# A change to a kernel

A Trainium2 kernel in raw Bass. Each change is traced through the code before it is run; then its result is given, and at the end why.

## The inputs

From the reference program:

~~~python
kernel_name = 'mk_adj_resnorm_d2_adj_r2_5c8205'
~~~

The reference program's inputs, by name, type and shape:

~~~text
x: float32 [2048, 256]
adj: int32 [2048, 2048]
nodemask: int32 [2048]
L0_gnn_h_target: float32 [2048, 256]
L0_gnn_ln1_scale: float32 [256]
L0_gnn_ln1_bias: float32 [256]
L0_gnn_Wq: float32 [256, 256]
L0_gnn_bq: float32 [256]
L0_gnn_Wk: float32 [256, 256]
L0_gnn_bk: float32 [256]
L0_gnn_Wv: float32 [256, 256]
L0_gnn_bv: float32 [256]
L0_gnn_Wo: float32 [256, 256]
L0_gnn_bo: float32 [256]
L0_gnn_ln2_scale: float32 [256]
L0_gnn_ln2_bias: float32 [256]
L0_gnn_W1: float32 [256, 1024]
L0_gnn_W2: float32 [1024, 256]
L1_gnn_W_w: float32 [256, 256]
L1_gnn_W_b: float32 [256]
L1_gnn_a: float32 [64, 1]
~~~

## The kernel

This version passes the check below. Parts that the changes do not touch are left out, as marked.

~~~python
import concourse.bass as bass
from concourse import mybir
from contextlib import ExitStack
P = 128
N = 2048
D = 256
H = 8
HD = D // H
NT = N // P
NC = D // P
FF = 4 * D
NF = FF // P
VW = HD + 1
PAIRS = NT // 2
NU = NT * NT
NV = NU + 6
NS = 2 * H
EPS = 1e-5
NEG = -1e30
EMPTY = -1e29
SLOPE = 0.2
AR = 4
def build(nc, ln1_sc, ln1_bc, bqc_d, Wbc, x, h_target, adj_s, nodemask, ln1_s, ln1_b, Wq, Wk, bk, Wv, bv, Wo, bo,
          ln2_s, ln2_b, W1, W2, Ww, WwT, Wb, att_a, out):
    f32, bf16, i32 = mybir.dt.float32, mybir.dt.bfloat16, mybir.dt.int32
    ALU, ACT, AX = mybir.AluOpType, mybir.ActivationFunctionType, mybir.AxisListType
    ds = bass.ds
    with ExitStack() as ctx:
        def sb(name, shape, dt=f32):
            return ctx.enter_context(nc.sbuf_tensor(name, shape, dt))
        def pb(name, shape):
            return ctx.enter_context(nc.psum_tensor(name, shape, f32))
        def sem(name):
            return ctx.enter_context(nc.semaphore(name))
        xs = sb("xs", [P, NT, D])
        ht = sb("ht", [P, NT, D])
        krows = sb("krows", [P, NT, D])
        vrows = sb("vrows", [P, NT, H * VW])
        qT = sb("qT", [P, NT, NC, P])
        macc = sb("macc", [P, NT, H])
        vmean = sb("vmean", [P, D])
        k_dram = [nc.dram_tensor(f"k_dram{l}", (N, D), f32).ap() for l in range(2)]
        v_dram = [nc.dram_tensor(f"v_dram{l}", (N, H * VW), f32).ap() for l in range(2)]
# ... lines 44 to 70 left out
        before = sb("before", [P, P], bf16)
        nhalf = sb("nhalf", [P, 2 * NT])
# ... lines 73 to 83 left out
        stats = sb("stats", [P, 4, 6])
        mv = sb("mv", [P, 2 * NT, 2])
        mv4 = sb("mv4", [P, 4, 2])
        ve = sb("ve", [P, 2 * NT])
        rstd = sb("rstd", [P, 2 * NT])
# ... lines 89 to 122 left out
        ctx = whole
        Oacc = sb("Oacc", [P, NT, H * VW])
        ctx = ExitStack()
        urow = [sb(f"urow{r}", [P, 2], i32) for r in range(2)]
# ... lines 127 to 134 left out
        Z = [sb(f"Z{r}", [P, H * P]) for r in range(2)]
        Y = sb("Y", [P, H * P])
        Pr = [sb(f"Pr{r}", [P, H * P]) for r in range(2)]
        PTs = [sb(f"PTs{r}", [P, H * P]) for r in range(2)]
        mu = sb("mu", [P, H])
        old = [sb(f"old{r}", [P, H]) for r in range(2)]
        dm = [sb(f"dm{r}", [P, H]) for r in range(2)]
        ea = [sb(f"ea{r}", [P, H]) for r in range(2)]
        ctx.close()
        ctx = ExitStack()
        e8 = sb("e8", [P, NT, H])
        w8 = sb("w8", [P, NT, H])
        l8 = sb("l8", [P, NT, H])
        ctxr = sb("ctxr", [P, 2, D])
        tmpr = sb("tmpr", [P, 2, D])
        z = sb("z", [P, 2, D])
        y = sb("y", [P, 2, D])
        yx = sb("yx", [P, 2, D])
        ctxT = sb("ctxT", [P, 2, NC, P])
        yT = sb("yT", [P, NC, 2, P])
        h1 = sb("h1", [P, NF, 2 * P])
        x1s = sb("x1s", [P, 2, D])
        x1T = sb("x1T", [P, 2, NC, P])
        qrow = sb("qrow", [P, 2, D])
        ctx.close()
        ctx = whole
# ... lines 161 to 166 left out
        adj_ld = [sem(f"adj_ld{r}") for r in range(AR)]
        adj_used, consts, dconsts, waug = sem("adj_used"), sem("consts"), sem("dconsts"), sem("waug")
        ve_ready, rstd_ready = sem("ve_ready"), sem("rstd_ready")
        xn_ready, xn_used, ht_done = sem("xn_ready"), sem("xn_used"), sem("ht_done")
        tx_ready, hT_ready, hT_used = sem("tx_ready"), sem("hT_ready"), sem("hT_used")
# ... lines 172 to 179 left out
        carrier = sem("carrier")
        out_done = sem("out_done")
        S = []
        for l in range(2):
            S.append({n: sem(f"{n}_{l}") for n in (
                "k_got0", "k_got1", "v_got0", "v_got1", "m_got0", "m_got1", "q_got0", "q_got1",
                "listed", "vlisted", "mask_ready", "kt_ready", "kt_done", "s_ready", "s_free",
                "y_ready", "z_ready", "exp_done", "ea_done", "pt_ready", "pt_done",
                "pv_done", "merged", "q_clear")})
        M = [{n: sem(f"{n}_m{l}") for n in (
            "w8_ready", "ctx_ready", "ctxT_ready", "ctxT_done", "wo_ready", "ve_ready",
            "rstd_ready", "y_ready", "yT_ready", "yT_done", "h1_ready", "h1_done", "ff_ready",
            "yx_ready", "x1_ready", "x1T_ready", "x1T_done", "h_ready", "h_done",
            "qrT_ready", "qT_done", "neg_ready", "exp_ready", "out_ready")} for l in range(2)]
        block = ctx.enter_context(nc.Block())
        def meet(e, k):
            e.drain().then_inc(phase, 1)
            e.wait_ge(phase, 5 * k)
        def load4(engine, table, p, top):
            return nc.values_load_multi_w_load_instructions(
                table[0:1, ds(p, 1), :].rearrange("o p f -> o (p f)"), engines=[engine], min_val=0,
                max_val=top)[1]
        def wait_alone(e, semaphore, value):
            e.wait_ge(semaphore, value)
            e.sem_inc(carrier, 1)
        def heads(ap, w):
            return ap.rearrange("p (h w) -> p h w", w=w)
        def values(ap):
            return heads(ap, VW)[:, :, 0:HD]
        def store_rows(g, l, j, n):
            g.dma_start(k_dram[l].rearrange("(p a) w -> p a w", a=NT)[:, ds(j, n), :],
                        krows[:, ds(j, n), :]).then_inc(kv_stored[l], 16)
            g.dma_start(v_dram[l].rearrange("(p a) w -> p a w", a=NT)[:, ds(j, n), :],
                        vrows[:, ds(j, n), :]).then_inc(kv_stored[l], 16)
        SMALL = 16 * 15
        def sync_attention(sp, l):
            s = S[l]
            np_ = sp.value_load(npair[0:1, 0:1], min_val=1, max_val=NU // 2)
            def bring(u, r, j):
                sp.wait_ge(s["s_ready"], u + 1)
                for a in range(4):
                    rows = slice(HD * a, HD * a + HD)
                    sp.dma_start(qz[r][rows, a:H:4, :],
                                 qT[rows, ds(j, 1), :, :].rearrange("p o c t -> p (o c) t")
                                 ).then_inc(s[f"q_got{r}"], 16)
            sp.wait_ge(s["q_clear"], 1)
            tiles = load4(mybir.EngineType.SP, tile4, 0, NT - 1)
            bring(0, 0, tiles[2])
            bring(1, 1, tiles[3])
            with sp.Fori(0, np_) as p:
                tiles = load4(mybir.EngineType.SP, tile4, p + 1, NT - 1)
                bring(p * 2 + 2, 0, tiles[2])
                bring(p * 2 + 3, 1, tiles[3])
            for r in range(2):
                wait_alone(sp, s[f"q_got{r}"], (np_ + 1) * 64)
        @block.sync
        def _(sp):
            sp.dma_start(xs[:, :, :], x.rearrange("(p a) d -> p a d", a=NT)).then_inc(ld_x, 16)
            sp.dma_start(ht[:, :, :], h_target.rearrange("(p a) d -> p a d", a=NT)).then_inc(ld_h, 16)
            adj_v = adj_s.rearrange("(p i j) a -> p i (j a)", i=NT, j=NT)
            for r in range(AR):
                sp.dma_start(adjb[r][:, :], adj_v[:, r, :]).then_inc(adj_ld[r], 16)
            with sp.Fori(1, NT // AR) as it:
                for r in range(AR):
                    sp.wait_ge(adj_used, it * AR + (r + 1 - AR))
                    sp.dma_start(adjb[r][:, :], adj_v[:, ds(it * AR + r, 1), :].rearrange(
                        "p i n -> p (i n)")).then_inc(adj_ld[r], 16)
            meet(sp, 1)
            sync_attention(sp, 0)
            meet(sp, 2)
            with sp.Fori(0, PAIRS) as i:
                sp.wait_ge(M[0]["h_done"], i * 2 + 2)
                store_rows(sp, 1, i * 2, 2)
            sp.wait_ge(kv_stored[1], 32 * PAIRS)
            meet(sp, 3)
            sync_attention(sp, 1)
            meet(sp, 4)
            sp.wait_ge(out_done, 16 * NT // 2)
        def pool_attention(g, l):
            s = S[l]
            np_ = g.value_load(npair[0:1, 0:1], min_val=1, max_val=NU // 2)
            def sources(u, r, c):
                wait_alone(g, s["mask_ready"], u + 1)
                wait_alone(g, s["kt_ready"], u + 1)
                g.tensor_copy(urow[r][:, 0:1], srow[:, ds(c, 1)])
                g.tensor_copy(uinv[r][:, :], invalid[:, ds(c, 1)])
                g.tensor_copy(urow[r][:, 1:2], mrow[:, ds(c, 1)]).then_inc(s["listed"], 1)
                wait_alone(g, s["listed"], u + 1)
                g.indirect_dma_start(Mg[r][:, :], None, adj_s,
                                     bass.IndirectOffsetOnAxis(ap=urow[r][:, 1:2], axis=0)
                                     ).then_inc(s[f"m_got{r}"], 16)
                g.indirect_dma_start(Kg[r][:, :], None, k_dram[l],
                                     bass.IndirectOffsetOnAxis(ap=urow[r][:, 0:1], axis=0)
                                     ).then_inc(s[f"k_got{r}"], 16)
            def gather_values(r):
                g.indirect_dma_start(Vg[r][:, :], None, v_dram[l],
                                     bass.IndirectOffsetOnAxis(ap=vrow[r][:, 0:1], axis=0)
                                     ).then_inc(s[f"v_got{r}"], 16)
            def source_values(u, r, c):
                wait_alone(g, s["pv_done"], u + 1)
                g.tensor_copy(vrow[r][:, 0:1], srow[:, ds(c, 1)]).then_inc(s["vlisted"], 1)
                wait_alone(g, s["vlisted"], u + 2)
                gather_values(r)
            for r in range(2):
                last = g.memset(qz[r][:, :, :], 0.0)
            last.then_inc(s["q_clear"], 1)
            g.memset(PTs[1][:, :], 0.0)
            g.memset(vrow[1][:, :], 0).then_inc(s["vlisted"], 1)
            wait_alone(g, s["vlisted"], 1)
            gather_values(1)
            first = g.value_load(npair[0:1, 3:4], min_val=0, max_val=NU)
            sources(0, 0, first)
            columns = load4(mybir.EngineType.Pool, col4, 0, NU)
            sources(1, 1, columns[0])
            source_values(0, 0, first)
            sources(2, 0, columns[1])
            third = g.value_load(npair[0:1, 1:2], min_val=0, max_val=NU)
            sources(3, 1, third)
            with g.Fori(0, np_) as p:
                columns = load4(mybir.EngineType.Pool, col4, p, NU)
                sources(p * 2 + 4, 0, columns[2])
                source_values(p * 2 + 1, 1, columns[0])
                sources(p * 2 + 5, 1, columns[3])
                source_values(p * 2 + 2, 0, columns[1])
            for n in ("m_got", "k_got"):
                for r in range(2):
                    wait_alone(g, s[f"{n}{r}"], (np_ + 2) * 16)
            for r in range(2):
                wait_alone(g, s[f"v_got{r}"], (np_ + 1) * 16)
        @block.gpsimd
        def _(g):
# ... lines 311 to 327 left out
            g.drain()
            g.affine_select(out=identf[:, :], in_=identf[:, :], compare_op=ALU.not_equal, fill=1.0,
                            base=0, pattern=[[-1, P]], channel_multiplier=1)
            g.affine_select(out=before[:, :], in_=before[:, :], compare_op=ALU.is_ge, fill=0.0,
                            base=-1, pattern=[[1, P]], channel_multiplier=-1)
            g.drain().then_inc(consts, 1)
            g.wait_ge(ve_ready, 1)
            g.tensor_tensor(rstd[:, :], ve[:, :], nhalf[:, :], ALU.pow).then_inc(rstd_ready, 1)
            g.wait_ge(ld_small, SMALL)
            g.drain().then_inc(ht_done, 2)
            g.tensor_tensor(bobc[:, :], bobc[:, :], b1bc[:, :], ALU.add)
            g.drain()
            with g.Fori(0, NT // AR) as it:
                for k in range(AR):
                    j = it * AR + k
                    row = ht[:, ds(j, 1), :].rearrange("p o d -> p (o d)")
                    g.wait_ge(xn_ready, j + 1)
                    g.tensor_tensor(row, xn[k % 2][:, 1, :], s1bc[:, :], ALU.mult)
                    g.drain().then_inc(ht_done, 1)
                    g.tensor_tensor(row, row, bobc[:, :], ALU.add)
                wait_alone(g, kv_done, it * AR + (AR + 2))
                store_rows(g, 0, it * AR, AR)
            g.wait_ge(kv_stored[0], 32 * NT // AR)
            meet(g, 1)
            pool_attention(g, 0)
            meet(g, 2)
            g.memset(krows[:, :, :], 0.0)
            g.memset(qrow[:, :, :], 0.0)
            g.drain()
            g.memset(krows[:, :, 0:D:HD], 1.0)
            g.memset(qrow[:, :, 1:D:HD], 1.0)
            g.drain().then_inc(consts, 1)
            m = M[0]
            def average(i):
                for k in range(2):
                    mine = Oacc[:, ds(i * 2 + k, 1), :].rearrange("p o w -> p (o w)")
                    g.tensor_tensor(heads(ctxr[:, k, :], HD), values(mine),
                                    w8[:, ds(i * 2 + k, 1), :].rearrange("p o h -> p (o h)")
                                    .unsqueeze(2).broadcast_to([P, H, HD]), ALU.mult)
                    g.tensor_tensor(heads(tmpr[:, k, :], HD), heads(vmean[:, :], HD),
                                    e8[:, ds(i * 2 + k, 1), :].rearrange("p o h -> p (o h)")
                                    .unsqueeze(2).broadcast_to([P, H, HD]), ALU.mult)
                g.drain()
                g.tensor_tensor(ctxr[:, :, :], ctxr[:, :, :], tmpr[:, :, :], ALU.add
                                ).then_inc(m["ctx_ready"], 1)
            def rsqrt(count):
                g.wait_ge(m["ve_ready"], count)
                g.tensor_tensor(rstd[:, 0:2], ve[:, 0:2], nhalf[:, 0:2], ALU.pow
                                ).then_inc(m["rstd_ready"], 1)
            def residual(i):
                g.wait_ge(m["y_ready"], i + 1)
                g.tensor_tensor(yx[:, :, :], y[:, :, :], xs[:, ds(i * 2, 2), :], ALU.add
                                ).then_inc(m["yx_ready"], 1)
            g.wait_ge(m["w8_ready"], 1)
            average(0)
            rsqrt(1)
            average(1)
            residual(0)
            rsqrt(2)
            with g.Fori(1, PAIRS - 1) as i:
                rsqrt(i * 2 + 1)
                average(i + 1)
                residual(i)
                rsqrt(i * 2 + 2)
            rsqrt(PAIRS * 2 - 1)
            residual(PAIRS - 1)
            rsqrt(PAIRS * 2)
            meet(g, 3)
            pool_attention(g, 1)
            meet(g, 4)
            m = M[1]
            with g.Fori(0, NT // 2) as it:
                g.wait_ge(m["ve_ready"], it + 1)
                g.tensor_tensor(rstd[:, 0:2], ve[:, 0:2], nhalf[:, 0:2], ALU.pow
                                ).then_inc(m["rstd_ready"], 1)
                wait_alone(g, m["out_ready"], it + 1)
                g.dma_start(out.rearrange("(p a) d -> p a d", a=NT)[:, ds(it * 2, 2), :],
                            ht[:, ds(it * 2, 2), :]).then_inc(out_done, 16)
        def bcast(ap):
            return ap.partition_broadcast(P)
        def act_attention(act, l):
            s = S[l]
            np_ = act.value_load(npair[0:1, 0:1], min_val=1, max_val=NU // 2)
            act.drain().then_inc(s["kt_done"], 1)
            act.drain().then_inc(s["exp_done"], 2)
            act.drain().then_inc(s["ea_done"], 1)
            act.drain().then_inc(s["pt_done"], 1)
            act.preload_act_table(ACT.Exp)
            def keys(u, r):
                act.wait_ge(s["kt_ready"], u + 3)
                act.wait_ge(s["s_ready"], u + 1)
                act.activation(KTs[r][:, :], pKT[:, 0:D], ACT.Copy).then_inc(s["kt_done"], 1)
            def slope(u, r):
                act.wait_ge(s["s_ready"], u + 3)
                act.wait_ge(s["s_free"], u + 2)
                act.activation(Y[:, :], pS[r][:, :], ACT.Copy, scale=SLOPE).then_inc(s["y_ready"], 1)
            def weights(u, r):
                act.wait_ge(s["z_ready"], u + 3)
                act.wait_ge(s["pt_ready"], u + 1)
                act.activation(Pr[r][:, :], Z[r][:, :], ACT.Exp).then_inc(s["exp_done"], 1)
                act.activation(ea[r][:, :], dm[r][:, :], ACT.Exp).then_inc(s["ea_done"], 1)
            def transposed(u, r):
                act.wait_ge(s["pt_ready"], u + 3)
                act.wait_ge(s["pv_done"], u + 1)
                act.activation(PTs[r][:, :], pPT[:, :], ACT.Copy).then_inc(s["pt_done"], 1)
            keys(0, 0)
            keys(1, 1)
            if l == 1:
                slope(0, 0)
                slope(1, 1)
            keys(2, 0)
            with act.Fori(0, np_) as p:
                for r in range(2):
                    u = p * 2 + r
                    weights(u, r)
                    if l == 1:
                        slope(u + 2, r)
                    transposed(u, r)
                    keys(u + 3, 1 - r)
        @block.scalar
        def _(act):
            def small(dst, src):
                act.dma_start(dst, src).then_inc(ld_small, 16)
            for c in range(NC):
                rows = slice(P * c, P * c + P)
# ... lines 453 to 479 left out
            with act.Fori(0, NT // 2) as it:
                def scale(j, r):
                    act.wait_ge(tx_ready, j + 1)
                    act.wait_ge(hT_used, j + 1)
                    for i in range(2):
                        for c in range(NC):
                            last = act.activation(
                                hT[r][:, i, c, :], pS[r][:, (2 * i + c) * P:(2 * i + c + 1) * P],
                                ACT.Identity, bias=b1c[:, c:c + 1], scale=s1c[:, c:c + 1])
                    last.then_inc(hT_ready, 1)
                def queries(j, r):
                    act.wait_ge(qp_ready, j + 1)
                    for c in range(NC):
                        last = act.activation(
                            qT[:, ds(j, 1), c, :].rearrange("p o t -> p (o t)"),
                            (pKT, pO)[r][:, c * P:(c + 1) * P],
                            ACT.Identity, bias=bqc[:, c:c + 1], scale=float(HD) ** -0.5)
                    last.then_inc(q_done, 1)
# ... lines 498 to 505 left out
            act.preload_act_table(ACT.Gelu_apprx_tanh)
            def turned(i, src, dst, ready, done):
                act.wait_ge(m[ready], i + 1)
                act.activation(dst, src, ACT.Copy).then_inc(m[done], 1)
            def turned_ctx(i):
                turned(i, pS[0][:, 0:512], ctxT[:, :, :, :].rearrange("p k c t -> p (k c t)"),
                       "ctxT_ready", "ctxT_done")
            def turned_y(i):
                turned(i, pS[1][:, 0:512], yT[:, :, :, :].rearrange("p c k t -> p (c k t)"),
                       "yT_ready", "yT_done")
            def turned_x1(i):
                act.wait_ge(m["x1_ready"], i + 1)
                act.activation(xs[:, ds(i * 2, 2), :], x1s[:, :, :], ACT.Copy)
                turned(i, pKT[:, :], x1T[:, :, :, :].rearrange("p k c t -> p (k c t)"),
                       "x1T_ready", "x1T_done")
            def turned_q(i):
                turned(i, pKT[:, :], qT[:, ds(i * 2, 2), :, :].rearrange("p k c t -> p (k c t)"),
                       "qrT_ready", "qT_done")
            def gelu(i):
                for f in range(NF // 2):
                    act.wait_ge(m["h1_ready"], i * (NF // 2) + (f + 1))
                    act.activation(h1[:, 2 * f:2 * f + 2, :].rearrange("p f t -> p (f t)"),
                                   (pS[1][:, 512:1024], pPT[:, 0:512])[f % 2],
                                   ACT.Gelu_apprx_tanh).then_inc(m["h1_done"], 1)
            act.drain().then_inc(m["qT_done"], 1)
            turned_ctx(0)
            turned_y(0)
            gelu(0)
            turned_ctx(1)
            turned_y(1)
            with act.Fori(1, PAIRS - 1) as i:
                gelu(i)
                turned_x1(i - 1)
                turned_ctx(i + 1)
                turned_y(i + 1)
                turned_q(i - 1)
            gelu(PAIRS - 1)
            turned_x1(PAIRS - 2)
            turned_q(PAIRS - 2)
            turned_x1(PAIRS - 1)
            turned_q(PAIRS - 1)
            meet(act, 3)
            act_attention(act, 1)
            meet(act, 4)
            m = M[1]
            with act.Fori(0, NT // 2) as it:
                act.wait_ge(m["neg_ready"], it + 1)
                act.activation(tmpr[:, :, :], tmpr[:, :, :], ACT.Exp).then_inc(m["exp_ready"], 1)
        def vector_attention(v, l):
            s = S[l]
            np_ = v.value_load(npair[0:1, 0:1], min_val=1, max_val=NU // 2)
            v.memset(macc[:, :, :], NEG)
            v.memset(Oacc[:, :, :], 0.0)
            for r in range(2):
                v.memset(ea[r][:, :], 1.0)
            v.memset(pO[:, 0:H * VW], 0.0)
            v.drain().then_inc(s["mask_ready"], 2)
            v.drain().then_inc(s["s_free"], 2)
            v.drain().then_inc(s["z_ready"], 2)
            def per_tile(a, j):
                return a[:, ds(j, 1), :].rearrange("p o w -> p (o w)")
            def mask(u, r, half):
                v.wait_ge(s[f"m_got{r}"], half * 16 + 16)
                v.wait_ge(s["s_ready"], u + 1)
                v.tensor_scalar(Mb[r][:, :], Mg[r][:, :], 0.0, uinv[r][:, 0:1], ALU.is_equal, ALU.max
                                ).then_inc(s["mask_ready"], 1)
            def leak(u, r):
                v.wait_ge(s["y_ready"], u + 1)
                v.wait_ge(s["exp_done"], u + 1)
                v.tensor_tensor(Z[r][:, :], pS[r][:, :], Y[:, :], ALU.max).then_inc(s["s_free"], 1)
            def add(u, j):
                mine = per_tile(Oacc, j)
                v.wait_ge(s["pv_done"], u + 3)
                v.tensor_tensor(mine, mine, pO[:, 0:H * VW], ALU.add).then_inc(s["merged"], 1)
            def rescale(u, r, j):
                mine = per_tile(Oacc, j)
                v.wait_ge(s["ea_done"], u + 2)
                v.tensor_tensor(heads(mine, VW), heads(mine, VW),
                                ea[r][:, :].unsqueeze(2).broadcast_to([P, H, VW]), ALU.mult)
            def step(u, r, tiles):
# ... lines 586 to 596 left out
                v.tensor_tensor(heads(Z[r][:, :], P), heads(scores[:, :], P),
                                kept.unsqueeze(2).broadcast_to([P, H, P]), ALU.subtract
                                ).then_inc(s["z_ready"], 1)
                add(u - 2, tiles[0])
# ... lines 601 to 604 left out
            if l == 1:
                leak(0, 0)
            with v.Fori(0, np_) as p:
                tiles = load4(mybir.EngineType.DVE, tile4, p, NT - 1)
                for r in range(2):
# ... lines 610 to 615 left out
                v.drain()
                add(np_ * 2 + (r - 2), tiles[r])
        def averaging_weights(v, ready):
            sums = Oacc[:, :, :].rearrange("p j (h w) -> p j h w", w=VW)[:, :, :, HD]
            v.tensor_scalar(e8[:, :, :], macc[:, :, :], EMPTY, None, ALU.is_lt)
            v.drain()
            v.tensor_tensor(l8[:, :, :], e8[:, :, :], sums, ALU.add)
            v.tensor_scalar(w8[:, :, :], e8[:, :, :], -1.0, 1.0, ALU.mult, ALU.add)
            v.drain()
            v.reciprocal(l8[:, :, :], l8[:, :, :])
            v.drain()
            v.tensor_tensor(w8[:, :, :], w8[:, :, :], l8[:, :, :], ALU.mult).then_inc(ready, 1)
        def averages(v, j0, dst):
            for k in range(2):
                j = ds(j0 + k, 1)
                v.tensor_tensor(heads(dst[:, k, :], HD),
                                values(Oacc[:, j, :].rearrange("p o w -> p (o w)")),
                                w8[:, j, :].rearrange("p o h -> p (o h)").unsqueeze(2)
                                .broadcast_to([P, H, HD]), ALU.mult)
                v.tensor_tensor(heads(tmpr[:, k, :], HD), heads(vmean[:, :], HD),
                                e8[:, j, :].rearrange("p o h -> p (o h)").unsqueeze(2)
                                .broadcast_to([P, H, HD]), ALU.mult)
            v.drain()
            v.tensor_tensor(dst[:, :, :], dst[:, :, :], tmpr[:, :, :], ALU.add)
            v.drain()
        def statistics(v, rows, ready):
            v.drain()
            for k in range(2):
                v.bn_stats(stats[:, k, :], rows[:, k, :])
            v.drain()
            for k in range(2):
                v.bn_aggr(mv[:, k, :], stats[:, k, :])
            v.drain()
            v.tensor_scalar(ve[:, 0:2], mv[:, 0:2, 1], EPS, None, ALU.add).then_inc(ready, 1)
        def between(v):
            m = M[0]
            def norm2(i, count):
                v.wait_ge(m["wo_ready"], i + 1)
                v.tensor_tensor(z[:, :, :], pS[0][:, 512:1024].rearrange("p (k d) -> p k d", k=2),
                                ht[:, ds(i * 2, 2), :], ALU.add)
                statistics(v, z, m["ve_ready"])
                v.wait_ge(m["rstd_ready"], count)
                for k in range(2):
                    v.tensor_scalar(y[:, k, :], z[:, k, :], mv[:, k, 0:1], rstd[:, k:k + 1],
                                    ALU.subtract, ALU.mult)
                v.drain()
                for k in range(2):
                    v.scalar_tensor_tensor(y[:, k, :], y[:, k, :], tm[:, ds(i * 2 + k, 1)],
                                           s2bc[:, :], ALU.mult, ALU.mult)
                v.drain()
                for k in range(2):
                    v.scalar_tensor_tensor(y[:, k, :], b2bc[:, :], tm[:, ds(i * 2 + k, 1)],
                                           y[:, k, :], ALU.mult, ALU.add)
                v.drain().then_inc(m["y_ready"], 1)
            def norm3(i, count):
                v.wait_ge(m["yx_ready"], i + 1)
                v.wait_ge(m["ff_ready"], i + 1)
                v.tensor_tensor(z[:, :, :], pPT[:, 512:1024].rearrange("p (k d) -> p k d", k=2),
                                yx[:, :, :], ALU.add)
                statistics(v, z, m["ve_ready"])
                v.wait_ge(m["rstd_ready"], count)
                for k in range(2):
                    v.tensor_scalar(x1s[:, k, :], z[:, k, :], mv[:, k, 0:1], rstd[:, k:k + 1],
                                    ALU.subtract, ALU.mult)
                v.drain().then_inc(m["x1_ready"], 1)
            def values_scores(i):
                for k in range(2):
                    v.wait_ge(m["h_ready"], i * 2 + (k + 1))
                    j, h = i * 2 + k, (pO, pS[1])[k]
                    v.tensor_tensor(values(vrows[:, ds(j, 1), :].rearrange("p o d -> p (o d)")),
                                    heads(h[:, 0:D], HD), heads(bh[:, 0:D], HD), ALU.add)
                    v.tensor_tensor(qrow[:, k, 0:D:HD], h[:, D:D + H], bh[:, D:D + H], ALU.add)
                    v.tensor_tensor(krows[:, ds(j, 1), 1:D:HD].rearrange("p o h -> p (o h)"),
                                    h[:, D + H:D + NS], bh[:, D + H:D + NS], ALU.add)
                    v.drain().then_inc(m["h_done"], 1)
            averaging_weights(v, m["w8_ready"])
            v.wait_ge(ld_late, 16 * 7)
            v.wait_ge(consts, 2)
            norm2(0, 1)
            norm2(1, 2)
            with v.Fori(1, PAIRS - 1) as i:
                norm3(i - 1, i * 2 + 1)
                values_scores(i - 1)
                norm2(i + 1, i * 2 + 2)
            norm3(PAIRS - 2, PAIRS * 2 - 1)
            values_scores(PAIRS - 2)
            norm3(PAIRS - 1, PAIRS * 2)
            values_scores(PAIRS - 1)
            v.wait_ge(vm_ready, 2)
            v.tensor_copy(vmean[:, :], pS[0][:, 0:D])
        def ending(v):
            m = M[1]
            averaging_weights(v, m["w8_ready"])
            v.drain()
            with v.Fori(0, NT // 2) as it:
                j0 = it * 2
                averages(v, j0, ctxr)
                v.tensor_scalar(tmpr[:, :, :], ctxr[:, :, :], 0.0, None, ALU.min
                                ).then_inc(m["neg_ready"], 1)
                v.scalar_tensor_tensor(y[:, :, :].rearrange("p k d -> p (k d)"),
                                       ctxr[:, :, :].rearrange("p k d -> p (k d)"), 0.0,
                                       xs[:, ds(j0, 2), :].rearrange("p k d -> p (k d)"),
                                       ALU.max, ALU.add)
                v.drain()
                v.wait_ge(m["exp_ready"], it + 1)
                v.scalar_tensor_tensor(y[:, :, :].rearrange("p k d -> p (k d)"),
                                       tmpr[:, :, :].rearrange("p k d -> p (k d)"), -1.0,
                                       y[:, :, :].rearrange("p k d -> p (k d)"), ALU.add, ALU.add)
                statistics(v, y, m["ve_ready"])
                v.wait_ge(m["rstd_ready"], it + 1)
                for k in range(2):
                    v.tensor_scalar(ht[:, ds(j0 + k, 1), :].rearrange("p o d -> p (o d)"), y[:, k, :],
                                    mv[:, k, 0:1], rstd[:, k:k + 1], ALU.subtract, ALU.mult)
                v.drain().then_inc(m["out_ready"], 1)
        @block.vector
        def _(v):
            v.wait_ge(ld_x, 16)
            v.wait_ge(ld_h, 16)
            with v.Fori(0, NT // 2) as it:
                for k in range(2):
                    for i, src in enumerate((xs, ht)):
                        v.bn_stats(stats[:, 2 * k + i, :],
                                   src[:, ds(it * 2 + k, 1), :].rearrange("p o d -> p (o d)"))
                v.drain()
                for k in range(4):
                    v.bn_aggr(mv4[:, k, :], stats[:, k, :])
                v.drain()
                v.tensor_copy(mv[:, ds(it * 4, 4), :], mv4[:, :, :])
            v.drain()
            v.tensor_scalar(ve[:, :], mv[:, :, 1], EPS, None, ALU.add).then_inc(ve_ready, 1)
            v.wait_ge(ld_small, SMALL)
            v.tensor_scalar(tm[:, :], nmi[:, :], 1.0, None, ALU.is_equal)
            v.tensor_scalar(bqc[:, :], bqc[:, :], float(HD) ** -0.5, None, ALU.mult)
            v.wait_ge(consts, 1)
            v.tensor_copy(identb[:, :], identf[:, :])
            v.tensor_scalar(negi[:, :, :], identf[:, :].unsqueeze(1).broadcast_to([P, 4, P]), NEG,
                            None, ALU.mult)
            for c in range(NC):
                for q in range(4):
                    rows = slice(HD * q, HD * q + HD)
                    for i in range(2):
                        h = i * H + 4 * c + q
                        v.tensor_copy(ablk[rows, c, h:h + 1], acol[rows, i:i + 1])
            v.tensor_copy(bhm[:, :, :], bhc[:, :].unsqueeze(2).broadcast_to([P, NC, P]))
            v.drain().then_inc(dconsts, 1)
            v.drain().then_inc(kv_done, 2)
            v.wait_ge(rstd_ready, 1)
            with v.Fori(0, NT // AR) as it:
                def normalise(j, r):
                    v.wait_ge(xn_used, j + 1)
                    v.wait_ge(ht_done, j + 1)
                    for i, src in enumerate((xs, ht)):
                        last = v.tensor_scalar(
                            xn[r][:, i, :], src[:, ds(j, 1), :].rearrange("p o d -> p (o d)"),
                            mv[:, ds(j * 2 + i, 1), 0:1].rearrange("p o d -> p (o d)"),
                            rstd[:, ds(j * 2 + i, 1)], ALU.subtract, ALU.mult)
                    last.then_inc(xn_ready, 1)
                def edges(j, k):
                    v.wait_ge(adj_ld[k], it * 16 + 16)
                    v.tensor_reduce(anyf[:, ds(j * NT, NT)],
                                    adjb[k][:, :].rearrange("p (j a) -> p j a", a=P), AX.X, ALU.max,
                                    apply_absolute_value=True).then_inc(adj_used, 1)
                def keys_values(j, r):
                    v.wait_ge(kvp_ready, j + 1)
                    kvp = pPT[:, 512 * r:512 * r + 512]
                    v.scalar_tensor_tensor(krows[:, ds(j, 1), :].rearrange("p o d -> p (o d)"),
                                           kvp[:, 0:D], tm[:, ds(j, 1)], bkv[:, 0:D],
                                           ALU.mult, ALU.add)
                    v.scalar_tensor_tensor(values(vrows[:, ds(j, 1), :].rearrange("p o d -> p (o d)")),
                                           heads(kvp[:, D:2 * D], HD), tm[:, ds(j, 1)],
                                           heads(bkv[:, D:2 * D], HD),
                                           ALU.mult, ALU.add).then_inc(kv_done, 1)
                for half in range(AR // 2):
                    pair = [(it * AR + (2 * half + r), r) for r in range(2)]
# ... lines 790 to 795 left out
            v.drain()
            v.tensor_scalar(any16[:, :], anyf[:, :], 0.0, None, ALU.is_gt).then_inc(any_ready, 1)
            v.wait_ge(pos_ready, 1)
            v.scalar_tensor_tensor(place[:, :], pS[0][:, 512:512 + NU], 1.0, any16[:, :],
# ... lines 800 to 897 left out
        def mean_values(pe):
            for j in range(NT):
                last = pe.matmul(heads(pS[0][:, 0:D], HD), onesm[:, :], values(vrows[:, j, :]),
                                 start=(j == 0), stop=(j == NT - 1))
            last.then_inc(vm_ready, 1)
# ... lines 903 to 909 left out
            def turn_keys(u, r, half):
                pe.wait_ge(s[f"k_got{r}"], half * 16 + 16)
                pe.wait_ge(s["kt_done"], u + 1)
                for c in range(NC):
                    last = pe.transpose(pKT[:, c * P:(c + 1) * P], Kg[r][:, c * P:(c + 1) * P],
                                        identf[:, :])
                last.then_inc(s["kt_ready"], 1)
# ... lines 917 to 930 left out
            def turn_weights(u, r):
                pe.wait_ge(s["exp_done"], u + 3)
                pe.wait_ge(s["pt_done"], u + 1)
                for h in range(H):
                    last = pe.transpose(pPT[:, h * P:(h + 1) * P], Pr[r][:, h * P:(h + 1) * P],
                                        identf[:, :])
                last.then_inc(s["pt_ready"], 1)
            def weigh(u, r, half):
                pe.wait_ge(s["pt_done"], u + 2)
                pe.wait_ge(s[f"v_got{r}"], half * 16 + 16)
                pe.wait_ge(s["merged"], u + 2)
                for h in range(H):
                    last = pe.matmul(pO[:, h * VW:(h + 1) * VW], PTs[r][:, h * P:(h + 1) * P],
                                     Vg[r][:, h * VW:(h + 1) * VW], start=True, stop=True)
                last.then_inc(s["pv_done"], 1)
# ... lines 946 to 958 left out
        def dense(pe):
            m = M[0]
            def turn(dst, rows, order, ready):
                for b, (k, c) in enumerate(order):
                    last = pe.transpose(dst[:, b * P:(b + 1) * P], rows[:, k, c * P:(c + 1) * P],
                                        identf[:, :])
                last.then_inc(ready, 1)
            by_tile = [(k, c) for k in range(2) for c in range(NC)]
            by_chunk = [(k, c) for c in range(NC) for k in range(2)]
            def project_out(i):
                pe.wait_ge(m["ctx_ready"], i + 1)
                turn(pS[0], ctxr, by_tile, m["ctxT_ready"])
                pe.wait_ge(m["ctxT_done"], i + 1)
                for k in range(2):
                    for c in range(NC):
                        last = pe.matmul(pS[0][:, 512 + D * k:512 + D * (k + 1)], ctxT[:, k, c, :],
                                         wo[:, c, :], start=(c == 0), stop=(c == NC - 1))
                last.then_inc(m["wo_ready"], 1)
            def turn_y(i):
                pe.wait_ge(m["y_ready"], i + 1)
                turn(pS[1], y, by_chunk, m["yT_ready"])
            def widen(i):
                pe.wait_ge(m["yT_done"], i + 1)
                for f in range(NF):
                    if f % 2 == 0 and f >= 4:
                        pe.wait_ge(m["h1_done"], i * (NF // 2) + (f // 2 - 1))
                    bank = (pS[1][:, 512:1024], pPT[:, 0:512])[(f // 2) % 2]
                    for c in range(NC):
                        last = pe.matmul(bank[:, (f % 2) * 2 * P:(f % 2 + 1) * 2 * P],
                                         w1[:, c, f * P:(f + 1) * P],
                                         yT[:, c, :, :].rearrange("p k t -> p (k t)"),
                                         start=(c == 0), stop=(c == NC - 1))
                    if f % 2:
                        last.then_inc(m["h1_ready"], 1)
            def narrow(i):
                pe.wait_ge(m["h1_done"], i * (NF // 2) + NF // 2)
                for k in range(2):
                    for f in range(NF):
                        last = pe.matmul(pPT[:, 512 + D * k:512 + D * (k + 1)],
                                         h1[:, f, k * P:(k + 1) * P], w2[:, f, :],
                                         start=(f == 0), stop=(f == NF - 1))
                last.then_inc(m["ff_ready"], 1)
            def project_values(i):
                pe.wait_ge(m["x1_ready"], i + 1)
                pe.wait_ge(m["qT_done"], i + 1)
                turn(pKT, x1s, by_tile, m["x1T_ready"])
                pe.wait_ge(m["x1T_done"], i + 1)
                for k in range(2):
                    for c in range(NC):
                        last = pe.matmul((pO, pS[1])[k][:, 0:D + NS], x1T[:, k, c, :], wwT[:, c, :],
                                         start=(c == 0), stop=(c == NC - 1))
                    last.then_inc(m["h_ready"], 1)
            def turn_queries(i):
                pe.wait_ge(m["h_done"], i * 2 + 2)
                turn(pKT, qrow, by_tile, m["qrT_ready"])
            project_out(0)
            turn_y(0)
            widen(0)
            project_out(1)
            narrow(0)
            turn_y(1)
            with pe.Fori(1, PAIRS - 1) as i:
                widen(i)
                project_values(i - 1)
                project_out(i + 1)
                narrow(i)
                pe.wait_ge(m["h_done"], i * 2)
                turn_y(i + 1)
                turn_queries(i - 1)
            widen(PAIRS - 1)
            project_values(PAIRS - 2)
            narrow(PAIRS - 1)
            turn_queries(PAIRS - 2)
            project_values(PAIRS - 1)
            turn_queries(PAIRS - 1)
            pe.wait_ge(m["qT_done"], PAIRS + 1)
            mean_values(pe)
        @block.tensor
        def _(pe):
            pe.drain().then_inc(xn_used, 2)
            pe.drain().then_inc(hT_used, 2)
            pe.wait_ge(consts, 1)
            pe.wait_ge(ld_w, 16 * 6)
            with pe.Fori(0, NT // 2) as it:
                def turn(j, r):
                    pe.wait_ge(xn_ready, j + 1)
                    pe.wait_ge(hT_ready, j + 1)
                    for i in range(2):
                        for c in range(NC):
                            last = pe.transpose(pS[r][:, (2 * i + c) * P:(2 * i + c + 1) * P],
                                                xn[r][:, i, c * P:(c + 1) * P], identf[:, :])
                    last.then_inc(tx_ready, 1)
                    pe.drain().then_inc(xn_used, 1)
# ... lines 1052 to 1118 left out
def kernel(x, adj, nodemask, L0_gnn_h_target, L0_gnn_ln1_scale, L0_gnn_ln1_bias, L0_gnn_Wq,
# ... lines 1120 to 1125 left out
    def by_chunk(a, width):
        return np.asarray(a).reshape(-1, width).T
# ... lines 1128 to 1139 left out
    args = {k: nc.dram_tensor(f"in_{k}", a.shape, mybir.dt.from_np(a.dtype),
                              kind="ExternalInput").ap() for k, a in host.items()}
    args["out"] = nc.dram_tensor("out_0", (N, D), mybir.dt.float32, kind="ExternalOutput").ap()
# ... lines 1143 to 1146 left out
~~~

## The check

Each version is built for the chip and then run in the instruction-level simulator with its race detector on. The run must end, and the outputs must be finite and agree with the reference within bounds. A version can fail by a data race, a semaphore race, a deadlock, NaN or inf, wrong values, a read of memory that it has not written, or a refusal by the build. The simulator fills memory that was never written with NaN and refuses most reads of bytes that still belong to an earlier tile.

## Change 1, to the kernel above

~~~diff
--- before.py
+++ after.py
@@ -145,6 +145,8 @@
         e8 = sb("e8", [P, NT, H])
         w8 = sb("w8", [P, NT, H])
         l8 = sb("l8", [P, NT, H])
+        negmean = sb("negmean", [P, NT])
+        shift = sb("shift", [P, NT])
         ctxr = sb("ctxr", [P, 2, D])
         tmpr = sb("tmpr", [P, 2, D])
         z = sb("z", [P, 2, D])
@@ -190,7 +192,7 @@
             "w8_ready", "ctx_ready", "ctxT_ready", "ctxT_done", "wo_ready", "ve_ready",
             "rstd_ready", "y_ready", "yT_ready", "yT_done", "h1_ready", "h1_done", "ff_ready",
             "yx_ready", "x1_ready", "x1T_ready", "x1T_done", "h_ready", "h_done",
-            "qrT_ready", "qT_done", "neg_ready", "exp_ready", "out_ready")} for l in range(2)]
+            "qrT_ready", "qT_done", "mean_ready", "c_ready", "relu_done", "exp_ready", "out_ready")} for l in range(2)]
         block = ctx.enter_context(nc.Block())
         def meet(e, k):
             e.drain().then_inc(phase, 1)
@@ -211,6 +213,8 @@
                         krows[:, ds(j, n), :]).then_inc(kv_stored[l], 16)
             g.dma_start(v_dram[l].rearrange("(p a) w -> p a w", a=NT)[:, ds(j, n), :],
                         vrows[:, ds(j, n), :]).then_inc(kv_stored[l], 16)
+        def mean_part(j):
+            return qT[:, ds(j, 1), :, :].rearrange("p o c t -> p (o c t)")
         SMALL = 16 * 15
         def sync_attention(sp, l):
             s = S[l]
@@ -254,7 +258,11 @@
             meet(sp, 3)
             sync_attention(sp, 1)
             meet(sp, 4)
-            sp.wait_ge(out_done, 16 * NT // 2)
+            with sp.Fori(0, PAIRS) as i:
+                sp.wait_ge(M[1]["out_ready"], i + 1)
+                sp.dma_start(out.rearrange("(p a) d -> p a d", a=NT)[:, ds(i * 2, 2), :],
+                             krows[:, ds(i * 2, 2), :]).then_inc(out_done, 16)
+            sp.wait_ge(out_done, 16 * PAIRS)
         def pool_attention(g, l):
             s = S[l]
             np_ = g.value_load(npair[0:1, 0:1], min_val=1, max_val=NU // 2)
@@ -351,12 +359,6 @@
             meet(g, 1)
             pool_attention(g, 0)
             meet(g, 2)
-            g.memset(krows[:, :, :], 0.0)
-            g.memset(qrow[:, :, :], 0.0)
-            g.drain()
-            g.memset(krows[:, :, 0:D:HD], 1.0)
-            g.memset(qrow[:, :, 1:D:HD], 1.0)
-            g.drain().then_inc(consts, 1)
             m = M[0]
             def average(i):
                 for k in range(2):
@@ -380,8 +382,15 @@
                                 ).then_inc(m["yx_ready"], 1)
             g.wait_ge(m["w8_ready"], 1)
             average(0)
+            g.wait_ge(m["ctxT_ready"], 1)
+            average(1)
+            g.memset(qrow[:, :, :], 0.0)
+            g.drain()
+            g.memset(qrow[:, :, 1:D:HD], 1.0)
             rsqrt(1)
-            average(1)
+            g.memset(krows[:, :, :], 0.0)
+            g.drain()
+            g.memset(krows[:, :, 0:D:HD], 1.0).then_inc(consts, 1)
             residual(0)
             rsqrt(2)
             with g.Fori(1, PAIRS - 1) as i:
@@ -396,13 +405,20 @@
             pool_attention(g, 1)
             meet(g, 4)
             m = M[1]
-            with g.Fori(0, NT // 2) as it:
-                g.wait_ge(m["ve_ready"], it + 1)
-                g.tensor_tensor(rstd[:, 0:2], ve[:, 0:2], nhalf[:, 0:2], ALU.pow
+            g.wait_ge(m["w8_ready"], 1)
+            with g.Fori(0, PAIRS) as i:
+                for k in range(2):
+                    last = g.tensor_tensor(heads(mean_part(i * 2 + k), HD), heads(vmean[:, :], HD),
+                                           e8[:, ds(i * 2 + k, 1), :].rearrange("p o h -> p (o h)")
+                                           .unsqueeze(2).broadcast_to([P, H, HD]), ALU.mult)
+                last.then_inc(m["mean_ready"], 1)
+            with g.Fori(0, PAIRS) as i:
+                pair = ds(i * 2, 2)
+                wait_alone(g, m["ve_ready"], i + 1)
+                g.tensor_tensor(rstd[:, pair], ve[:, pair], nhalf[:, 0:2], ALU.pow)
+                g.drain()
+                g.tensor_tensor(shift[:, pair], negmean[:, pair], rstd[:, pair], ALU.mult
                                 ).then_inc(m["rstd_ready"], 1)
-                wait_alone(g, m["out_ready"], it + 1)
-                g.dma_start(out.rearrange("(p a) d -> p a d", a=NT)[:, ds(it * 2, 2), :],
-                            ht[:, ds(it * 2, 2), :]).then_inc(out_done, 16)
         def bcast(ap):
             return ap.partition_broadcast(P)
         def act_attention(act, l):
@@ -529,9 +545,9 @@
                                    ACT.Gelu_apprx_tanh).then_inc(m["h1_done"], 1)
             act.drain().then_inc(m["qT_done"], 1)
             turned_ctx(0)
+            turned_ctx(1)
             turned_y(0)
             gelu(0)
-            turned_ctx(1)
             turned_y(1)
             with act.Fori(1, PAIRS - 1) as i:
                 gelu(i)
@@ -548,9 +564,25 @@
             act_attention(act, 1)
             meet(act, 4)
             m = M[1]
-            with act.Fori(0, NT // 2) as it:
-                act.wait_ge(m["neg_ready"], it + 1)
-                act.activation(tmpr[:, :, :], tmpr[:, :, :], ACT.Exp).then_inc(m["exp_ready"], 1)
+            def exponentials(i):
+                e = vrows[:, ds(i * 2, 2), 0:D]
+                wait_alone(act, m["c_ready"], i + 1)
+                act.activation(e, krows[:, ds(i * 2, 2), :], ACT.Relu, scale=-1.0
+                               ).then_inc(m["relu_done"], 1)
+                wait_alone(act, m["relu_done"], i + 1)
+                act.activation(e, e, ACT.Exp, scale=-1.0).then_inc(m["exp_ready"], 1)
+            def normalised(i):
+                wait_alone(act, m["rstd_ready"], i + 1)
+                for k in range(2):
+                    j = i * 2 + k
+                    last = act.activation(krows[:, ds(j, 1), :], ht[:, ds(j, 1), :], ACT.Identity,
+                                          bias=shift[:, ds(j, 1)], scale=rstd[:, ds(j, 1)])
+                last.then_inc(m["out_ready"], 1)
+            exponentials(0)
+            with act.Fori(0, PAIRS - 1) as i:
+                exponentials(i + 1)
+                normalised(i)
+            normalised(PAIRS - 1)
         def vector_attention(v, l):
             s = S[l]
             np_ = v.value_load(npair[0:1, 0:1], min_val=1, max_val=NU // 2)
@@ -625,19 +657,6 @@
             v.reciprocal(l8[:, :, :], l8[:, :, :])
             v.drain()
             v.tensor_tensor(w8[:, :, :], w8[:, :, :], l8[:, :, :], ALU.mult).then_inc(ready, 1)
-        def averages(v, j0, dst):
-            for k in range(2):
-                j = ds(j0 + k, 1)
-                v.tensor_tensor(heads(dst[:, k, :], HD),
-                                values(Oacc[:, j, :].rearrange("p o w -> p (o w)")),
-                                w8[:, j, :].rearrange("p o h -> p (o h)").unsqueeze(2)
-                                .broadcast_to([P, H, HD]), ALU.mult)
-                v.tensor_tensor(heads(tmpr[:, k, :], HD), heads(vmean[:, :], HD),
-                                e8[:, j, :].rearrange("p o h -> p (o h)").unsqueeze(2)
-                                .broadcast_to([P, H, HD]), ALU.mult)
-            v.drain()
-            v.tensor_tensor(dst[:, :, :], dst[:, :, :], tmpr[:, :, :], ALU.add)
-            v.drain()
         def statistics(v, rows, ready):
             v.drain()
             for k in range(2):
@@ -690,9 +709,9 @@
                     v.drain().then_inc(m["h_done"], 1)
             averaging_weights(v, m["w8_ready"])
             v.wait_ge(ld_late, 16 * 7)
-            v.wait_ge(consts, 2)
             norm2(0, 1)
             norm2(1, 2)
+            v.wait_ge(consts, 2)
             with v.Fori(1, PAIRS - 1) as i:
                 norm3(i - 1, i * 2 + 1)
                 values_scores(i - 1)
@@ -705,28 +724,60 @@
             v.tensor_copy(vmean[:, :], pS[0][:, 0:D])
         def ending(v):
             m = M[1]
+            def average(i):
+                for k in range(2):
+                    j = ds(i * 2 + k, 1)
+                    v.tensor_tensor(heads(krows[:, j, :].rearrange("p o d -> p (o d)"), HD),
+                                    values(Oacc[:, j, :].rearrange("p o w -> p (o w)")),
+                                    w8[:, j, :].rearrange("p o h -> p (o h)").unsqueeze(2)
+                                    .broadcast_to([P, H, HD]), ALU.mult)
+            def fill(i):
+                pair = krows[:, ds(i * 2, 2), :].rearrange("p k d -> p (k d)")
+                v.wait_ge(m["mean_ready"], i + 1)
+                v.tensor_tensor(pair, pair, qT[:, ds(i * 2, 2), :, :].rearrange("p k c t -> p (k c t)"),
+                                ALU.add).then_inc(m["c_ready"], 1)
+            def positive(i):
+                v.scalar_tensor_tensor(ht[:, ds(i * 2, 2), :], krows[:, ds(i * 2, 2), :], 0.0,
+                                       xs[:, ds(i * 2, 2), :], ALU.max, ALU.add)
+            def negative(i):
+                v.wait_ge(m["exp_ready"], i + 1)
+                v.scalar_tensor_tensor(ht[:, ds(i * 2, 2), :], vrows[:, ds(i * 2, 2), 0:D], -1.0,
+                                       ht[:, ds(i * 2, 2), :], ALU.add, ALU.add)
+            def moments(i):
+                for k in range(2):
+                    v.bn_stats(stats[:, k, :], ht[:, ds(i * 2 + k, 1), :].rearrange("p o d -> p (o d)"))
+            def gather_moments():
+                for k in range(2):
+                    v.bn_aggr(mv[:, k, :], stats[:, k, :])
+            def hand_over(i):
+                v.tensor_scalar(negmean[:, ds(i * 2, 2)], mv[:, 0:2, 0], -1.0, None, ALU.mult)
+                v.tensor_scalar(ve[:, ds(i * 2, 2)], mv[:, 0:2, 1], EPS, None, ALU.add
+                                ).then_inc(m["ve_ready"], 1)
             averaging_weights(v, m["w8_ready"])
             v.drain()
-            with v.Fori(0, NT // 2) as it:
-                j0 = it * 2
-                averages(v, j0, ctxr)
-                v.tensor_scalar(tmpr[:, :, :], ctxr[:, :, :], 0.0, None, ALU.min
-                                ).then_inc(m["neg_ready"], 1)
-                v.scalar_tensor_tensor(y[:, :, :].rearrange("p k d -> p (k d)"),
-                                       ctxr[:, :, :].rearrange("p k d -> p (k d)"), 0.0,
-                                       xs[:, ds(j0, 2), :].rearrange("p k d -> p (k d)"),
-                                       ALU.max, ALU.add)
+            average(0)
+            v.drain()
+            fill(0)
+            v.drain()
+            positive(0)
+            with v.Fori(0, PAIRS - 1) as i:
+                average(i + 1)
+                negative(i)
                 v.drain()
-                v.wait_ge(m["exp_ready"], it + 1)
-                v.scalar_tensor_tensor(y[:, :, :].rearrange("p k d -> p (k d)"),
-                                       tmpr[:, :, :].rearrange("p k d -> p (k d)"), -1.0,
-                                       y[:, :, :].rearrange("p k d -> p (k d)"), ALU.add, ALU.add)
-                statistics(v, y, m["ve_ready"])
-                v.wait_ge(m["rstd_ready"], it + 1)
-                for k in range(2):
-                    v.tensor_scalar(ht[:, ds(j0 + k, 1), :].rearrange("p o d -> p (o d)"), y[:, k, :],
-                                    mv[:, k, 0:1], rstd[:, k:k + 1], ALU.subtract, ALU.mult)
-                v.drain().then_inc(m["out_ready"], 1)
+                fill(i + 1)
+                moments(i)
+                v.drain()
+                positive(i + 1)
+                gather_moments()
+                v.drain()
+                hand_over(i)
+            negative(PAIRS - 1)
+            v.drain()
+            moments(PAIRS - 1)
+            v.drain()
+            gather_moments()
+            v.drain()
+            hand_over(PAIRS - 1)
         @block.vector
         def _(v):
             v.wait_ge(ld_x, 16)
@@ -1012,9 +1063,10 @@
                 pe.wait_ge(m["h_done"], i * 2 + 2)
                 turn(pKT, qrow, by_tile, m["qrT_ready"])
             project_out(0)
+            pe.wait_ge(m["ve_ready"], 1)
+            project_out(1)
             turn_y(0)
             widen(0)
-            project_out(1)
             narrow(0)
             turn_y(1)
             with pe.Fori(1, PAIRS - 1) as i:
~~~

### Trace

1. The diff, hunk by hunk.
- New `negmean` and `shift`, [P, NT] each (64 bytes per partition each), in the second overlay. `neg_ready` gives way to `mean_ready`, `c_ready`, `relu_done`.
- `mean_part` is a view of one tile of `qT`. SP takes over the output DMA, now from `krows`, after `out_ready`.
- Pool, middle phase: the memsets of `krows` and `qrow` move after `average(1)`; `average(1)` moves before `rsqrt(1)`, behind `ctxT_ready >= 1`.
- Pool, ending: mean parts into `qT`, then `rstd` and `shift` per pair.
- ScalarE: `turned_ctx(1)` moves ahead of `turned_y(0)`; the ending gains Relu and Identity.
- VectorE: `consts` wait moves behind `norm2(1)`; `averages` is removed; `ending` is rewritten.
- PE: `project_out(1)` moves ahead of `turn_y(0)`, behind `ve_ready >= 1`.

2. Pool, `ctxr` and `tmpr`. Does `average(1)` overwrite `ctxr` before PE has read tile pair 0? PE's `turn(pS[0], ctxr, by_tile, m["ctxT_ready"])` puts the increment on its last transpose, and the Trainium skill's TensorE page has matmuls complete in program order. So `g.wait_ge(m["ctxT_ready"], 1)` closes it. `average(2)` follows `rsqrt(3)`, whose `ve_ready` 3 comes from `norm3(0)`, which waited on `ff_ready` 1; on PE `narrow(0)` follows `project_out(1)`. Closed.

3. PE, `pS[0]` and `ctxT`. `project_out(0)` raises `wo_ready` to 1. VectorE computes z from `pS[0][:, 512:1024]`, drains inside `statistics`, then raises `ve_ready` to 1. PE waits for that value before `project_out(1)` writes the bank again. The low bank was read by `turned_ctx(0)`, waited for with `ctxT_done >= 1` inside `project_out(0)`. The write of `ctxT` by `turned_ctx(1)` follows `ctxT_ready` 2, which is behind the matmuls of pair 0 on PE. These accesses are ordered.

4. Is there a cycle in the prologue? Pool: average(0), `ctxT_ready` 1, average(1), `ctx_ready` 2, rsqrt(1). VectorE: norm2(0) needs `wo_ready` 1 and `rstd_ready` 1. PE: project_out(0), `ve_ready` 1, project_out(1), which needs `ctx_ready` 2 and `ctxT_done` 2. ScalarE provides both turned contexts before it asks for `yT_ready`. Then `y_ready` 1 releases turn_y(0). Each wait has its producer ahead, so no deadlock.

5. The reader of `y` for pair 0. There is a single `y = sb("y", [P, 2, D])`. `turn_y(0)` waits `y_ready >= 1` and transposes `y` into `pS[1]`. `norm2(1)` then overwrites all of `y`. Question: what makes VectorE hold until that transpose has read?
- Before the change PE ran project_out(0), turn_y(0), widen(0), project_out(1). `norm2(1)` opens with `v.wait_ge(m["wo_ready"], i + 1)`, value 2, whose increment was behind turn_y(0) on PE.
- After the change `wo_ready` reaches 2 in project_out(1), which precedes turn_y(0). That wait no longer covers the transposes.

6. The remaining edges into `norm2(1)` before its first write of `y`: `v.wait_ge(m["rstd_ready"], count)` with count 2. Pool raises it in `rsqrt(2)`. Its nearest predecessors on Pool are the `krows` memsets (no wait), `residual(0)` (waits `y_ready` 1, raised by VectorE itself) and `ve_ready` 2 (VectorE itself); further ahead come rsqrt(1), average(1) and the wait on `ctxT_ready` 1, which PE raises before turn_y(0). None waits on `yT_ready`, `yT_done`, `h1_ready` or any later PE increment. The moved `consts` wait comes after `norm2(1)` and is from Pool. So `v.tensor_scalar(y[:, k, :], ...)` in norm2(1) and `pe.transpose(..., rows[:, k, ...])` in turn_y(0) are unordered on SBUF bytes of `y`. PE may well read soon after `y_ready` 1, but no semaphore enforces it.

7. Does the loop restore it? At i = 1, norm2(2) waits `wo_ready` 3 from project_out(2), which follows turn_y(1) and widen(1). At i = 6, norm2(7) waits `wo_ready` 8, behind turn_y(6). Only the prologue pair is open; that is enough.

8. Moved memsets. `krows` had been read by the layer 0 stores; Pool waited on `kv_stored[0]`. The first VectorE writes to `krows` and `qrow` are in values_scores(0), behind `consts` 2. The `qrow` ones are followed by a drain before the counting memset. Closed.

9. Ending, ownership. `e8` is ready before `w8_ready`; `qT` is free after meet 4; `vmean` is written before meet 3. SP's stores of `vrows` and `krows` were waited for before meet 3. `fill(i)` waits `mean_ready`, with a drain after `average(i)`. `exponentials(i)` waits `c_ready` i+1. `normalised(i)` overwrites `krows` pair i after `rstd_ready` i+1, which descends through `ve_ready` from `positive(i)`, while ScalarE's own Relu read was confirmed by `relu_done`. SP sends it after `out_ready`. Slices reach column 15 of `ve`, `rstd` (32 wide), `negmean` and `shift` (16 wide). All operands are SBUF and the dtypes fp32.

10. Ending, same-engine order. On VectorE `positive(0)` writes `ht` pair 0; the first trip then runs `average(1)` and `negative(0)`, which reads those bytes, with no drain. `exp_ready` 1 descends from `c_ready` 1, raised by fill(0) before positive(0), so it does not confirm positive(0). Two instructions lie between; the skill's Vector page measured one intervening op as removing the stale read, so values are probably right, yet no semaphore or drain orders the pair. In later trips the drain after `gather_moments()` separates them. This is a second possible race.

11. Weighing. Values are likely correct on a favourable schedule, and counts agree on all waits. The missing edge between turn_y(0) and norm2(1) exists on every schedule and comes before the ending. A detector that goes by ordering should report it first, as a write of `y` against PE's read; the undrained `ht` read in the ending ranks second. The forecast is a data race.

Verdict before the run: it fails with a data race (chance of passing: 8 in 100).

### Result

The version failed with a data race.

~~~text
RaceCondition: Single-core race (core 0)
WRITE(y) without proper synchronization with prior op READ(y) which is PE instruction #1475, but this WRITE is only synchronized with PE instructions through #1474.
Prior Instruction I-4041 :  PE Matmult wait:S[y_ready_m0]>=1 out=[dt.float32@pS1_set:[[1024, 128], [1, 128]]] in=[dt.float32@identf_set:[[128, 128], [1, 128]], dt.float32@y_set:[[512, 128], [1, 128]]] start_tensor_calc=True stop_tensor_calc=True is_transpose=True tile_size=(128, 128) tile_position=(0, 0) 
Current Instruction I-2848 : DVE TensorScalarPtr wait:S[rstd_ready_m0]>=2 out=[dt.float32@y_set:[[512, 128], [1, 256]]] in=[dt.float32@z_set:[[512, 128], [1, 256]], dt.float32@mv_set:[[64, 128], [1, 1]], dt.float32@rstd_set:[[32, 128], [1, 1]]] op0=AluOpType.subtract reverse0=False op1=AluOpType.mult reverse1=False apply_transpose=False is_tensor_scalar_addr=False is_scalar_tensor_tensor=False is_tensor_tensor_scan=False negate_second_output=False 
~~~

## Trying a fix

Steps 5 and 6 found it: the DVE write of `y` waiting for `rstd_ready_m0` >= 2 is in `norm2(1, 2)`, and PE instruction #1475, waiting for `y_ready_m0` >= 1, is in `turn_y(0)`. A repair can supply `yT_ready` 1 before that write; step 10's undrained `ht` read gets a drain.

~~~diff
--- before.py
+++ after.py
@@ -711,4 +711,5 @@
             v.wait_ge(ld_late, 16 * 7)
             norm2(0, 1)
+            v.wait_ge(m["yT_ready"], 1)
             norm2(1, 2)
             v.wait_ge(consts, 2)
@@ -761,4 +762,5 @@
             v.drain()
             positive(0)
+            v.drain()
             with v.Fori(0, PAIRS - 1) as i:
                 average(i + 1)
~~~

`yT_ready` rises on the last transpose of `turn_y(0)`, so all reads of `y` precede `norm2(1)`. PE reaches it with `project_out(1)` and `y_ready` 1, neither of which needs `norm2(1)`: no cycle. The second increment needs `y_ready` 2, hence follows the new wait. The drain orders `positive(0)` before `negative(0)`. What remains is a fault in the rewritten ending that the first race hid, or one in left-out lines. Chance of passing: 83 in 100.

The patched version passed the check.

The run confirms that the two added lines together pass; the patched version was not run on a chip. The wait cures the race on `y`. The drain was not tested alone. In the forecast "all reads of `y` precede `norm2(1)`" is false: Pool's `residual(0)` reads `y` too, and `rstd_ready` 2 covers that read. The patch gives up overlapping `norm2(1)`'s sum and statistics with `turn_y(0)`; a wait inside `norm2`, just before `y` is written, would keep it, but that version was not run.

## Why change 1 failed

Each engine runs its own queue, and only a wait on an increment orders PE's read of `y` before VectorE's write; the Trainium skill's page "The Big Picture" has this rule. Before the change `wo_ready` 2 came behind `turn_y(0)` on PE and so covered its transposes. A chip has the same missing order, since that page calls unsynchronised access a real hazard. PE would probably read first, because `norm2(1)` still has its sum, statistics and Pool's power to do; no chip was run, so wrong values there are not shown.

The trace in hindsight. The forecast was right, and steps 5 and 6 decided it; both hold. The result confirms step 6. It leaves step 10 open, because the run stopped at the first fault. The patched version has a `v.drain()` between `positive(0)` and the loop, so that gap is closed there; whether the checker required the drain is not run. The pass also supports the closings in steps 2, 3, 4, 8 and 9 in the simulator. Neither deciding step rested on left-out lines.

To carry over. When a producer block is moved ahead of another block on one engine's queue, list every wait elsewhere on its semaphore and check which reads and writes that wait used to cover, above all in a prologue that reuses a single buffer.
